# A change to a kernel

A Trainium2 kernel in Tile for eight cores. Each change is traced through the code before it is run; then its result is given, and at the end why.

## The inputs

From the reference program:

~~~python
kernel_name = 'mk_seq_preln_d1_jaxref_r2_0fa339'
~~~

The reference program's inputs, by name, type and shape, before any split over the cores:

~~~text
L0_attn_x: bfloat16 [2, 4096, 512]
L0_attn_ln_gamma: bfloat16 [512]
L0_attn_ln_beta: bfloat16 [512]
L0_attn_W_in: bfloat16 [2048, 512]
L0_attn_conv_w: bfloat16 [1024, 1, 4]
L0_attn_conv_b: bfloat16 [1024]
L0_attn_A_log: bfloat16 [1024, 16]
L0_attn_D_param: bfloat16 [1024]
L0_attn_W_xproj: bfloat16 [33, 1024]
L0_attn_W_dt: bfloat16 [1024, 33]
L0_attn_b_dt: bfloat16 [1024]
L0_attn_W_out: bfloat16 [512, 1024]
L0_ffn_cond: bfloat16 [4, 2048, 256]
L0_ffn_mask: bfloat16 [4, 2048]
L0_ffn_W_shared: bfloat16 [512, 512]
L0_ffn_W_expert: bfloat16 [512, 512]
L0_ffn_W_gate: bfloat16 [512, 7]
L0_ffn_bias: bfloat16 [512]
~~~

## The kernel

This version passes the check below. Parts that the changes do not touch are left out, as marked.

~~~python
from concourse import mybir
import concourse.bass as bass
DT = mybir.dt
ALU = mybir.AluOpType
ACTF = mybir.ActivationFunctionType
AX = mybir.AxisListType
BF = DT.bfloat16
FP = DT.float32
T = 512
NCH = 8
NS = 16
EPS = 1e-5
LIMIT = 9.9
def input_shard_spec():
    return {}
def clamped_layer(tc, ins, out):
    import contextlib
    nc = tc.nc
    V, S, G, PE = nc.vector, nc.scalar, nc.gpsimd, nc.tensor
    x_in = ins["L0_attn_x"]
    xpd = nc.dram_tensor("clamp_xp", [128, 33], FP)
    with contextlib.ExitStack() as es:
        cp = es.enter_context(tc.tile_pool(name="c_const", bufs=1))
        wk = es.enter_context(tc.tile_pool(name="c_wk", bufs=1))
        pm = es.enter_context(tc.psum_pool(name="c_ps", bufs=3))
        def load(shape, src, name):
            t = cp.tile(shape, BF, name=name)
            nc.sync.dma_start(out=t[:], in_=src)
            return t
        def f32(t, shape, name):
            r = cp.tile(shape, FP, name=name)
            V.tensor_copy(out=r[:], in_=t[:])
            return r
        idf = cp.tile([128, 128], FP, name="c_idf")
        G.memset(idf[:], 1.0)
        G.affine_select(out=idf[:], in_=idf[:], pattern=[[-1, 128]], compare_op=ALU.is_equal,
                        fill=0.0, base=0, channel_multiplier=1)
        ident = cp.tile([128, 128], BF, name="c_ident")
        V.tensor_copy(out=ident[:], in_=idf[:])
        mhalf = cp.tile([128, 1], FP, name="c_mhalf")
# ... lines 41 to 50 left out
        A = cp.tile([128, 8, NS], FP, name="c_A")
        S.activation(A[:], al[:], ACTF.Exp)
        V.tensor_scalar(out=A[:], in0=A[:], scalar1=-1.0, scalar2=None, op0=ALU.mult)
        iA = cp.tile([128, 8, NS], FP, name="c_iA")
        V.tensor_scalar(out=iA[:], in0=A[:], scalar1=1e-8, scalar2=None, op0=ALU.add)
        V.reciprocal(out=iA[:], in_=iA[:])
        def transposed(nm, src, rows, cols, name):
# ... lines 58 to 60 left out
            nat = wk.tile([p, nr, cols], BF, name=f"{name}_n", tag="c_nat")
            nc.sync.dma_start(out=nat[:], in_=src.rearrange("(j p) k -> p j k", p=p))
            t = cp.tile([pk, nk, rows], BF, name=name)
            for k in range(nk):
                for j in range(nr):
                    tp = pm.tile([pk, p], BF, name="c_tp", tag="c_tp")
                    PE.transpose(out=tp[:], in_=nat[:, j, k * pk:(k + 1) * pk], identity=ident[0:p, 0:p])
                    V.tensor_copy(out=t[:, k, j * p:(j + 1) * p], in_=tp[:])
            return t
        wiT = transposed("in", ins["L0_attn_W_in"][:], 2048, 512, "c_wiT")
        woT = transposed("out", ins["L0_attn_W_out"][:], 512, 1024, "c_woT")
# ... lines 72 to 75 left out
        h = cp.tile([128, 8, NS], FP, name="c_h")
        xpre = cp.tile([128, 8, 131], FP, name="c_xpre")
        def rows_of(ps_shape, lhs, rhs, n, name):
            ps = pm.tile(ps_shape, FP, name=name, tag="c_mm")
            for k in range(n):
                PE.matmul(ps[:], lhsT=lhs(k), rhs=rhs(k), start=(k == 0), stop=(k == n - 1))
            return ps
        def norm(src, dst, sc, off):
            bst = wk.tile([128, 6], FP, name="c_bst")
            V.bn_stats(out=bst[:], in_=src[:])
            mv = wk.tile([128, 2], FP, name="c_mv")
            V.bn_aggr(out=mv[:], in_=bst[:])
            rs = wk.tile([128, 1], FP, name="c_rs")
            V.tensor_scalar(out=rs[:], in0=mv[:, 1:2], scalar1=sc, scalar2=off, op0=ALU.mult, op1=ALU.add)
            G.tensor_tensor(out=rs[:], in0=rs[:], in1=mhalf[:], op=ALU.pow)
            V.tensor_scalar(out=dst[:], in0=src[:], scalar1=mv[:, 0:1], scalar2=rs[:, 0:1], op0=ALU.subtract, op1=ALU.mult)
        def tile_of_tokens(bb, t0):
            xt = wk.tile([128, 512], BF, name="c_xt")
            nc.sync.dma_start(out=xt[:], in_=x_in[bb, bass.ds(t0, 128), :])
            xn = wk.tile([128, 512], BF, name="c_xn")
            norm(xt, xn, 1.0 + EPS, EPS * EPS)
            xnT = wk.tile([128, 4, 128], BF, name="c_xnT")
            for k in range(4):
                tp = pm.tile([128, 128], BF, name="c_tp", tag="c_tp")
# ... lines 100 to 102 left out
            zs = wk.tile([128, 8, 128], FP, name="c_zs")
            for m in range(16):
                ps = rows_of([128, 128], lambda k: wiT[:, k, m * 128:(m + 1) * 128], lambda k: xnT[:, k, :], 4, "c_pi")
                if m < 8:
                    V.tensor_copy(out=xpre[:, m, 3:131], in_=ps[:])
                else:
                    S.activation(zs[:, m - 8, :], ps[:], ACTF.Silu)
            acc = wk.tile([128, 8, 128], FP, name="c_acc")
# ... lines 111 to 116 left out
            xs = wk.tile([128, 8, 128], BF, name="c_xs")
            S.activation(xs[:], acc[:], ACTF.Silu)
            ps = rows_of([128, 33], lambda k: xs[:, k, :], lambda k: wxT[:, k, :], 8, "c_px")
            xp = wk.tile([128, 33], FP, name="c_xp")
            V.tensor_copy(out=xp[:], in_=ps[:])
            nc.sync.dma_start(out=xpd[:], in_=xp[:])
            bc = wk.tile([128, 128, 33], FP, name="c_bc")
# ... lines 124 to 126 left out
            xpb = wk.tile([33, 128], BF, name="c_xpb")
            V.tensor_copy(out=xpb[:], in_=ps[:])
            dtt = wk.tile([128, 8, 128], FP, name="c_dt")
# ... lines 130 to 133 left out
            y = wk.tile([128, 8, 128], FP, name="c_y")
            W = 16
            for t1 in range(0, 128, W):
                ts = slice(t1, t1 + W)
                a = wk.tile([128, W, 8, NS], FP, name="c_a", bufs=2)
                v = wk.tile([128, W, 8, NS], FP, name="c_v", bufs=2)
                def over(t):
                    return t.unsqueeze(2).to_broadcast([128, W, NS])
                def state(t):
                    return t.unsqueeze(1).to_broadcast([128, W, NS])
                for m in range(8):
                    V.tensor_tensor(out=a[:, :, m, :], in0=over(dtt[:, m, ts]), in1=state(A[:, m, :]), op=ALU.mult)
# ... lines 146 to 151 left out
                for t in range(W):
                    V.tensor_tensor(out=a[:, t], in0=a[:, t], in1=h[:] if t == 0 else v[:, t - 1], op=ALU.mult)
                    V.tensor_tensor(out=v[:, t], in0=v[:, t], in1=a[:, t], op=ALU.add)
                    V.tensor_scalar(out=v[:, t], in0=v[:, t], scalar1=10.0, scalar2=-10.0, op0=ALU.min, op1=ALU.max)
                V.tensor_copy(out=h[:], in_=v[:, W - 1])
                for m in range(8):
                    V.tensor_tensor(out=a[:, :, m, :], in0=v[:, :, m, :], in1=bc[:, ts, 1 + NS:33], op=ALU.mult)
                    V.tensor_reduce(out=y[:, m, ts], in_=a[:, :, m, :], axis=AX.X, op=ALU.add)
            yz = wk.tile([128, 8, 128], BF, name="c_yz")
# ... lines 161 to 165 left out
            x2 = wk.tile([128, 512], FP, name="c_x2")
            V.tensor_tensor(out=x2[:], in0=ps[:], in1=xt[:], op=ALU.add)
            xf = wk.tile([128, 512], BF, name="c_xf")
            norm(x2, xf, 1.0, EPS)
            xfT = wk.tile([128, 4, 128], BF, name="c_xfT")
            for k in range(4):
                tp = pm.tile([128, 128], BF, name="c_tp", tag="c_tp")
# ... lines 173 to 175 left out
            lg = wk.tile([128, 8], FP, name="c_lg")
            V.memset(lg[:], -3.0e38)
            V.tensor_copy(out=lg[:, 0:7], in_=ps[:])
            m8 = wk.tile([128, 8], FP, name="c_m8")
            V.max(out=m8[:], in_=lg[:])
            nm = wk.tile([128, 1], FP, name="c_nm")
            V.tensor_scalar(out=nm[:], in0=m8[:, 0:1], scalar1=-1.0, scalar2=None, op0=ALU.mult)
            e2 = wk.tile([128, 2], FP, name="c_e2")
            S.activation(e2[:], m8[:, 0:2], ACTF.Exp, bias=nm[:])
            den = wk.tile([128, 1], FP, name="c_den")
# ... lines 186 to 188 left out
            ws = wk.tile([128, 1], FP, name="c_ws")
# ... lines 190 to 194 left out
            ot = wk.tile([128, 512], BF, name="c_ot")
# ... lines 196 to 202 left out
def kernel(tc, ins, outs):
    nc = tc.nc
    V, S, G, PE = nc.vector, nc.scalar, nc.gpsimd, nc.tensor
# ... lines 206 to 210 left out
    xgd = [nc.dram_tensor(f"xgd{c}", [8, 128, 512], BF) for c in range(NCH)]
    cd = [nc.dram_tensor(f"cd{c}", [NS, T], BF) for c in range(NCH)]
    og = [nc.dram_tensor(f"og{c}", [8, 128, 512], BF) for c in range(NCH)]
    import contextlib
    fp = tc.tile_pool(name="flag", bufs=1)
    es0 = contextlib.ExitStack()
    flag = es0.enter_context(fp).tile([1, 1], DT.int32, name="flag")
    with contextlib.ExitStack() as es:
        cp = es.enter_context(tc.tile_pool(name="const", bufs=1))
        pers = es.enter_context(tc.tile_pool(name="pers", bufs=1))
        wk = es.enter_context(tc.tile_pool(name="wk", bufs=2))
        sm = es.enter_context(tc.tile_pool(name="sm", bufs=4))
        ap_ = es.enter_context(tc.tile_pool(name="ap", bufs=10))
        gp = es.enter_context(tc.tile_pool(name="gp", bufs=3))
        psw = es.enter_context(tc.psum_pool(name="psw", bufs=3))
        psy = es.enter_context(tc.psum_pool(name="psy", bufs=2))
        psm = es.enter_context(tc.psum_pool(name="psm", bufs=3))
        rvd = [nc.dram_tensor(f"rvd{c}", [128, 8, 256], BF) for c in range(NCH - 1)]
        flags = pers.tile([1, 8, 1], FP, name="flags")
        rlast = pers.tile([128, 8, 256], BF, name="rlast")
        recv = rvd + [rlast]
        xpd = [nc.dram_tensor(f"xpd{c}", [8, 32, T], BF) for c in range(NCH)]
        xpe = [nc.dram_tensor(f"xpe{c}", [8, 1, T], BF) for c in range(NCH)]
        es.enter_context(tc.manual_schedule(engines={mybir.EngineType.PE, mybir.EngineType.Activation,
                                                     mybir.EngineType.DVE, mybir.EngineType.Pool, mybir.EngineType.SP}))
        x0 = [wk.tile([128, 512], BF, name="x0", tag="xt", bufs=4) for j in range(4)]
        win = wk.tile([128, 4, 512], BF, name="win", tag="wnat", bufs=1)
# ... lines 238 to 242 left out
        def load(shape, src, name, eng=None, dt=BF):
            t = cp.tile(shape, dt, name=name)
            (eng or nc.sync).dma_start(out=t[:], in_=src)
            return t
        def own(nm):
            return ins[nm][bass.ds(q * 256, 256)]
        al = load([128, 2, NS], own("L0_attn_A_log").rearrange("(m p) n -> p m n", p=128), "al", nc.scalar)
        xown = [None] * 3
        for c in (1, 2):
            xown[c] = cp.tile([128, 512], BF, name=f"xown{c}")
# ... lines 253 to 257 left out
        wxp = cp.tile([33, 256], BF, name="wxp")
# ... lines 259 to 267 left out
        idf = cp.tile([128, 128], FP, name="idf")
        ident = cp.tile([128, 128], BF, name="ident")
# ... lines 270 to 272 left out
        mhalf = cp.tile([128, 4], FP, name="mhalf")
        V.memset(mhalf[:], -0.5)
        lgs = cp.tile([128, 8], FP, name="lgs")
        V.memset(lgs[:], -3.0e38)
        mone = cp.tile([128, 1], FP, name="mone")
        V.memset(mone[:], -1.0)
        ones1 = cp.tile([1, 128], BF, name="ones1")
        V.memset(ones1[:], 1.0)
        dmat = cp.tile([128, 65], BF, name="dmat")
        V.memset(dmat[:], 0.0)
        V.tensor_copy(out=ident[:], in_=idf[:])
# ... lines 284 to 287 left out
        hm = cp.tile([128, 2], FP, name="hm")
        V.tensor_reduce(out=hm[:], in_=idf[:].rearrange("p (h r) -> p h r", h=2), axis=AX.X, op=ALU.add)
        drep = cp.tile([128, 65, NS], BF, name="drep")
        def ln_tiles(xts, res):
            n = len(xts)
            mv = sm.tile([128, 4, 2], FP, name="mv")
            for i, xt in enumerate(xts):
                bst = sm.tile([128, 6], FP, name="bst")
                V.bn_stats(out=bst[:], in_=xt[:])
                V.bn_aggr(out=mv[:, i, :], in_=bst[:])
            vv = sm.tile([128, 4], FP, name="vv")
            V.tensor_scalar(out=vv[:, 0:n], in0=mv[:, 0:n, 1], scalar1=1.0 + EPS, scalar2=EPS * EPS,
                            op0=ALU.mult, op1=ALU.add)
            rs = sm.tile([128, 4], FP, name="rs")
            G.tensor_tensor(out=rs[:, 0:n], in0=vv[:, 0:n], in1=mhalf[:, 0:n], op=ALU.pow)
            yield
            for i, xt in enumerate(xts):
                xn = wk.tile([128, 512], BF, name="xn")
                V.tensor_scalar(out=xn[:], in0=xt[:], scalar1=mv[:, i, 0:1], scalar2=rs[:, i:i + 1],
                                op0=ALU.subtract, op1=ALU.mult)
                tp = psm.tile([128, 4, 128], BF, name="tp", tag="mm")
# ... lines 309 to 312 left out
        def f32(src, shape, name):
            t = cp.tile(shape, FP, name=name)
            V.tensor_copy(out=t[:], in_=src)
            return t
        A = cp.tile([128, 2, NS], FP, name="A")
        iA = cp.tile([128, 2, NS], FP, name="iA")
        Am = cp.tile([128, 2, NS], FP, name="Am")
        xm = pers.tile([128, NCH, 4], FP, name="xm")
        bTs = pers.tile([128, 4 * NCH, NS], BF, name="bTs")
        iAb = cp.tile([128, 2, NS], BF, name="iAb")
        iAr = cp.tile([128, 2, NS], FP, name="iAr")
        wt = cp.tile([128, 4, 4, 128], BF, name="wt")
        biasx = cp.tile([128, 4], FP, name="biasx")
        cdg = cp.tile([128, 2, 4, 128], BF, name="cdg")
        idg = cp.tile([128, 2, NS, 128], BF, name="idg")
        wxT = cp.tile([128, 2, 33], BF, name="wxT")
        sel = cp.tile([128, 32], BF, name="sel")
        selF = cp.tile([128, 32], FP, name="selF")
        wdBC = cp.tile([128, 2, 128], BF, name="wdBC")
        wd0 = cp.tile([4, 2, 128], BF, name="wd0")
        iAT = cp.tile([NS, 2, 128], BF, name="iAT")
        def prep_in():
            bps = psy.tile([128, 4], FP, name="bps", tag="yp0", bufs=1)
            for k in range(4):
                tp = psm.tile([128, 4, 128], BF, name="tp", tag="mm")
                for m in range(4):
                    PE.transpose(out=tp[:, m, :], in_=win[:, m, k * 128:(k + 1) * 128], identity=ident[:])
                wraw = wk.tile([128, 4, 128], BF, name="wraw", tag="ot", bufs=2)
# ... lines 341 to 347 left out
        def prep_conv():
            for m in range(2):
                for k in range(4):
                    V.tensor_scalar(out=cdg[:, m, k, :], in0=ident[:], scalar1=cwf[:, m, k:k + 1], scalar2=None, op0=ALU.mult)
            tp = psm.tile([128, 2, 34], BF, name="tpx", tag="mm")
            for m in range(2):
                PE.transpose(out=tp[:, m, 0:33], in_=wxp[:, m * 128:(m + 1) * 128], identity=ident[0:33, 0:33])
            V.tensor_copy(out=wxT[:], in_=tp[:, :, 0:33])
        def prep_A():
            S.activation(A[:], al[:], ACTF.Exp)
            V.tensor_scalar(out=A[:], in0=A[:], scalar1=-1.0, scalar2=None, op0=ALU.mult)
            V.tensor_scalar(out=iA[:], in0=A[:], scalar1=1e-8, scalar2=None, op0=ALU.add)
            V.reciprocal(out=iA[:], in_=iA[:])
            V.tensor_scalar(out=Am[:], in0=A[:], scalar1=0.001, scalar2=None, op0=ALU.mult)
            V.tensor_copy(out=iAb[:], in_=iA[:])
            V.tensor_copy(out=iAr[:], in_=iAb[:])
        def prep_x():
            V.tensor_reduce(out=selF[:], in_=idf[:].rearrange("p (r n) -> p n r", n=32), axis=AX.X, op=ALU.add)
            V.tensor_copy(out=sel[:], in_=selF[:])
            rp = wk.tile([128, 2, 132], BF, name="rep", bufs=1)
# ... lines 368 to 371 left out
            for wid, src, dst in ((128, lambda m: rp[:, m, 0:128], wdBC), (4, lambda m: rp[:, m, 128:132], wd0),
                                  (NS, lambda m: iAb[:, m, :], iAT)):
                tp = psm.tile([wid, 2, 128], BF, name="tpw", tag="mm")
# ... lines 375 to 377 left out
        woT = cp.tile([128, 2, 512], BF, name="woT")
        wsT = cp.tile([128, 4, 512], BF, name="wsT")
        weT = cp.tile([128, 4, 512], BF, name="weT")
        carry = [cp.tile([128, NS], BF, name=f"carry{m}") for m in range(2)]
        def late_weights():
            for m in range(2):
                for n in range(NS):
                    G.tensor_scalar(out=idg[:, m, n, :], in0=ident[:], scalar1=iAr[:, m, n:n + 1], scalar2=None, op0=ALU.mult)
        def ffn_weights():
            yield 28
            for m in range(2):
                tp = psm.tile([128, 4, 128], BF, name="tp", tag="mm")
# ... lines 390 to 393 left out
            for i, (nm, dst) in enumerate((("L0_ffn_W_shared", wsT), ("L0_ffn_W_expert", weT))):
                src = wk.tile([128, 4, 512], BF, name="wffn", tag="wnat", bufs=1)
                nc.sync.dma_start(out=src[:], in_=ins[nm][:].rearrange("(j p) k -> p j k", p=128))
                yield 32 + i * 9
                for k in range(4):
                    tp = psm.tile([128, 4, 128], BF, name="tp", tag="mm")
# ... lines 400 to 409 left out
        def fe0(c):
# ... lines 411 to 413 left out
            else:
                xt = wk.tile([128, 512], BF, name="xt", tag="xt", bufs=4)
                nc.sync.dma_start(out=xt[:], in_=x_in[bass.ds(b, 1), bass.ds(q * 128 + c * T, 128), :].rearrange("o p f -> (o p) f"))
            yield 4
            mv = sm.tile([128, 2], FP, name="mv1")
            bst = sm.tile([128, 6], FP, name="bst")
            V.bn_stats(out=bst[:], in_=xt[:])
            yield 5
            V.bn_aggr(out=mv[:], in_=bst[:])
            yield 6
            vv = sm.tile([128, 1], FP, name="vv1")
            V.tensor_scalar(out=vv[:], in0=mv[:, 1:2], scalar1=1.0 + EPS, scalar2=EPS * EPS, op0=ALU.mult, op1=ALU.add)
            rs = sm.tile([128, 1], FP, name="rs1")
            G.tensor_tensor(out=rs[:], in0=vv[:], in1=mhalf[:, 0:1], op=ALU.pow)
            yield 12
            xn = wk.tile([128, 512], BF, name="xn")
            V.tensor_scalar(out=xn[:], in0=xt[:], scalar1=mv[:, 0:1], scalar2=rs[:, 0:1], op0=ALU.subtract, op1=ALU.mult)
            yield 13
            tp = psm.tile([128, 4, 128], BF, name="tp", tag="mm")
# ... lines 433 to 435 left out
            snd = wk.tile([128, 512], BF, name="xsnd", bufs=1)
# ... lines 437 to 440 left out
            xnT = wk.tile([128, 4, 4, 128], BF, name="xnT", bufs=2)
# ... lines 442 to 444 left out
        def in_proj_x(c, f=None):
# ... lines 446 to 448 left out
            xpre = wk.tile([128, 2, T + 3], BF, name="xpre", bufs=2)
            d["xpre"] = xpre
            if c == 0:
                V.memset(xpre[:, :, 0:3], 0.0)
            else:
                S.copy(xpre[:, :, 0:3], st[c - 1]["xpre"][:, :, T:T + 3])
            for m in range(2):
                ps = psm.tile([128, T], FP, name="ps_in", tag="mm")
# ... lines 457 to 461 left out
                if f is not None and m == 0:
                    next(f)
                S.activation(xpre[:, m, 3:T + 3], ps[:], ACTF.Identity, bias=biasx[:, m:m + 1])
        def pre_x(c, fn=ACTF.Identity):
            d = st[c]
            yield 7
            xs = wk.tile([128, 2, T], BF, name="xs", bufs=3)
            d["xs"] = xs
            for m in range(2):
                ps = psm.tile([128, T], FP, name="ps_cv", tag="mm")
# ... lines 472 to 477 left out
        def pre_z(c, fn=ACTF.Identity):
            d = st[c]
            yield 15
            zs = wk.tile([128, 2, T], BF, name="zs", bufs=4)
            d["zs"] = zs
            for m in range(2):
                ps = psm.tile([128, T], FP, name="ps_z", tag="mm")
# ... lines 485 to 490 left out
        def pre_dt(c, fn=ACTF.Identity):
            d = st[c]
            yield 19
            dtt = wk.tile([128, 2, T], FP, name="dtt")
            d["dt"] = dtt
            g, gD = d["g"]
            for m in range(2):
                ps = psm.tile([128, T], FP, name="ps_dt", tag="mm")
                PE.matmul(ps[:], lhsT=wdBC[:, m, :], rhs=g[:], start=True, stop=False)
                PE.matmul(ps[:], lhsT=wd0[:, m, :], rhs=gD[:], start=False, stop=True)
                yield 20 + m
                S.activation(dtt[:, m, :], ps[:], fn, bias=bdtf[:, m:m + 1])
        def act_group(cx, cz, cd_):
# ... lines 504 to 511 left out
            yield 21
            xp = xproj(cx) if cx is not None else None
            if xp is not None:
                next(xp)
                next(xp)
                next(xp)
            if cd_ is not None:
                dtt = st[cd_]["dt"]
# ... lines 520 to 525 left out
        def silu_x(c):
            yield 5
            xs = st[c]["xs"]
            S.activation(xs[:], xs[:], ACTF.Silu)
        def xproj(c):
# ... lines 531 to 533 left out
            ps = psm.tile([33, T], FP, name="ps_xp", tag="mm")
# ... lines 535 to 537 left out
            xpb = wk.tile([33, T], BF, name="xpb", bufs=1)
# ... lines 539 to 544 left out
            g = wk.tile([128, T], BF, name="g")
            gd = wk.tile([4, T], BF, name="gd")
# ... lines 547 to 549 left out
        def x_tr(c):
# ... lines 551 to 553 left out
            tp = psm.tile([128, 4, 2, 128], BF, name="tp_xT", tag="mm")
# ... lines 555 to 558 left out
            xT = wk.tile([128, 2, 4, 2, 128], BF, name="xT", bufs=3)
            S.activation(xT[:, 0], tp[:], ACTF.Copy, scale=hm[:, 0:1])
            if c == 0:
                V.tensor_scalar(out=xT[:, 1], in0=tp[:], scalar1=hm[:, 1:2], scalar2=None, op0=ALU.mult)
            else:
                S.activation(xT[:, 1], tp[:], ACTF.Copy, scale=hm[:, 1:2])
            d["xT"] = xT
        def token_max(c):
            for i in range(4):
                yield 20 + i
                mj = wk.tile([128, 2, 2, 128], BF, name="mj", tag="jk", bufs=1)
                V.tensor_scalar(out=mj[:], in0=st[c]["xT"][:, :, i], scalar1=0.2785, scalar2=None, op0=ALU.max, op1=ALU.max,
                                accum_out=xm[:, c, i:i + 1])
        def fe2(c):
# ... lines 573 to 575 left out
            psc = psm.tile([NS, T], FP, name="ps_c", tag="mm")
            PE.matmul(psc[:], lhsT=sel[:, 16:32], rhs=g[:], start=True, stop=True)
            psb = psm.tile([128, 4, NS], FP, name="ps_bt", tag="mm")
# ... lines 579 to 582 left out
            crow = wk.tile([NS, T], BF, name="crow", bufs=1)
# ... lines 584 to 589 left out
            bl = wk.tile([128, NS], BF, name="bl", bufs=3)
            V.tensor_tensor(out=bl[:], in0=drep[:, 64, :], in1=bT[:, 3, :], op=ALU.mult)
            d["bl"] = bl
            bd = wk.tile([128, 4, 65, NS], BF, name="bd")
# ... lines 594 to 597 left out
        def fe3(c):
# ... lines 599 to 601 left out
            psb2 = psm.tile([NS, T], FP, name="ps_b", tag="mm")
# ... lines 603 to 605 left out
            cbp = wk.tile([NS, T], BF, name="cbp", bufs=1)
            V.tensor_tensor(out=cbp[:], in0=psb2[:], in1=crow[:], op=ALU.mult)
            xg = wk.tile([128, 2, T], BF, name="xg", bufs=3)
            d["xg"] = xg
            yield 23
            for m in range(2):
                ps = psm.tile([128, T], FP, name="ps_g", tag="mm")
# ... lines 613 to 616 left out
        def load_cbc(c, ng):
            t = wk.tile([128, 4, T], BF, name="cbc", bufs=3)
            nc.sync.dma_start(out=t[:].rearrange("p n t -> p (n t)"),
                              in_=cd[c][ng * 4:ng * 4 + 4, :].rearrange("n t -> (n t)").partition_broadcast(128))
            st[c].setdefault("cbc", {})[ng] = t
        SL = [(c, ng, m, k) for c in range(NCH) for ng in range(4) for m in range(2) for k in range(4)]
        NSL = len(SL)
        LA, LW, LAG = 9, 2, 9
        at, wps, gts, cgs = {}, {}, {}, {}
        def emit_a(s):
            c, ng, m, k = SL[s]
            n = ng * 4 + k
            a = ap_.tile([128, T], FP, name="a")
            S.activation(a[:], st[c]["dt"][:, m, :], ACTF.Exp, scale=A[:, m, n:n + 1], bias=Am[:, m, n:n + 1])
            at[s] = a
        def emit_w(s):
# ... lines 633 to 635 left out
            wp = psw.tile([128, T], FP, name="wp")
            for i in range(8):
                w = 65 if i < 7 else 64
                PE.matmul(wp[:, i * 64:i * 64 + w], lhsT=d["xT"][:, i % 2, i // 2, m, :], rhs=d["bd"][:, i // 2, 0:w, n],
                          start=(i == 0), stop=(i == 7 and c == 0), skip_group_check=True)
# ... lines 641 to 646 left out
        def emit_scan(s):
# ... lines 648 to 650 left out
            if k == 0:
                gts[g] = gp.tile([128, 4, T], BF, name="gt")
            gt = gts[g]
            V.tensor_tensor_scan(out=gt[:, k, :], data0=wps.pop(s)[:], data1=at.pop(s)[:],
                                 initial=0.0, op0=ALU.add, op1=ALU.mult)
            if k % 2:
                if k == 1:
                    cgs[g] = gp.tile([128, 4, T], BF, name="cg", bufs=3)
                ks = slice(k - 1, k + 1)
                if c < NCH - 1:
                    G.tensor_copy(out=carry[m][:, n - 1:n + 1], in_=gt[:, ks, T - 1])
                E = V if c == NCH - 1 and ng == 3 and m == 1 else G
                E.tensor_tensor(out=cgs[g][:, ks, :], in0=gt[:, ks, :], in1=st[c]["cbc"][ng][:, ks, :], op=ALU.mult)
        def emit_y(s):
            c, ng, m, k = SL[s]
            n = ng * 4 + k
            d = st[c]
            if n == 0:
                d[("yp", m)] = psy.tile([128, T], FP, name=f"yp{m}", bufs=1)
                if m == 0:
                    d["yz"] = wk.tile([128, 2, T], BF, name="yz")
            yp = d[("yp", m)]
            PE.matmul(yp[:], lhsT=idg[:, m, n, :], rhs=cgs[s // 4][:, k, :], start=(n == 0), stop=False)
            if n == NS - 1:
                PE.matmul(yp[:], lhsT=ident[:], rhs=d["xg"][:, m, :], start=False, stop=True)
                def fin():
                    V.tensor_tensor(out=d["yz"][:, m, :], in0=yp[:], in1=d["zs"][:, m, :], op=ALU.mult)
                later.append([2, fin])
        later = []
        def run_later(all_=False):
            for e in list(later):
                e[0] -= 1
                if e[0] < 0 or all_:
                    later.remove(e)
                    e[1]()
        def be(c):
            d = st[c]
            fast = c >= NCH - 2
            last = c == NCH - 1
            xr = wk.tile([128, 512], BF, name="xr", bufs=2)
            for h in range(2):
                nc.sync.dma_start(out=xr[h * 64:(h + 1) * 64, :], in_=x_in[h, bass.ds(pid * 64 + c * T, 64), :])
            yield 12
            snd = wk.tile([128, 8, 4, 64], BF, name="snd", tag="wnat", bufs=1)
            for j in range(4):
                ps = psm.tile([128, T], FP, name="ps_o", tag="mm")
                for m in range(2):
                    PE.matmul(ps[:], lhsT=woT[:, m, j * 128:(j + 1) * 128], rhs=d["yz"][:, m, :], start=(m == 0), stop=(m == 1))
                yield 13 + j
                (V.tensor_copy if last and j % 2 else S.copy)(snd[:, :, j, :], ps[:].rearrange("p (s t) -> p s t", s=8))
            n = cc.remote_dma_broadcast_einops(recv[c][:], snd[:].rearrange("p s j t -> p s (j t)"), remote_sem=sems[4 * c + 2],
                                               rearrange="R p S f -> S p R f")
            yield 25
            cc.wait_inc(sems[4 * c + 2], n, acquire=[recv[c][:]])
            if last:
                rt = rlast
            else:
                rt = wk.tile([128, 16, 2, 64], BF, name="rt", bufs=1)
                for h in range(2):
                    nc.sync.dma_start(out=rt[:, :, h, :], in_=recv[c][:, h * 4:h * 4 + 4, :].rearrange("p r (j t) -> p (r j) t", j=4))
            yield 29
            ps = psm.tile([128, 512], FP, name="ps_x2", tag="mm")
            PE.matmul(ps[:], lhsT=ident[:], rhs=xr[:], start=True, stop=False, skip_group_check=True)
            for r in range(4):
                for j in range(4):
                    if not last:
                        PE.matmul(ps[:, j * 128:(j + 1) * 128], lhsT=rt[:, r * 4 + j].rearrange("p h t -> p (h t)"), rhs=ident[:],
                                  start=False, stop=(r == 3 and j == 3), skip_group_check=True)
                        continue
                    for h in range(2):
                        PE.matmul(ps[h * 64:(h + 1) * 64, j * 128:(j + 1) * 128], lhsT=rt[:, h * 4 + r, j * 64:(j + 1) * 64], rhs=ident[:],
                                  start=False, stop=(h == 1 and r == 3 and j == 3), skip_group_check=True)
                yield 30 + r
            x2 = wk.tile([128, 512], FP, name="x2", bufs=1)
            SE = V if fast else G
            nmu = sm.tile([128, 1], FP, name="nmu")
            rs = sm.tile([128, 1], FP, name="rs2")
            vv = sm.tile([128, 1], FP, name="vv2")
            xf = wk.tile([128, 512], BF, name="xf", bufs=1)
            yield 34
            if fast:
                bst = sm.tile([128, 6], FP, name="bst")
                mv = sm.tile([128, 2], FP, name="mv1")
                S.copy(x2[:], ps[:])
                V.bn_stats(out=bst[:], in_=ps[:])
                V.bn_aggr(out=mv[:], in_=bst[:])
                V.tensor_scalar(out=vv[:], in0=mv[:, 1:2], scalar1=EPS, scalar2=None, op0=ALU.add)
                G.tensor_tensor(out=rs[:], in0=vv[:], in1=mhalf[:, 0:1], op=ALU.pow)
                V.tensor_scalar(out=xf[:], in0=x2[:], scalar1=mv[:, 0:1], scalar2=rs[:, 0:1], op0=ALU.subtract, op1=ALU.mult)
            else:
                s1 = sm.tile([128, 1], FP, name="s1")
                S.activation(x2[:], ps[:], ACTF.Identity, accum_out=s1[:])
                yield 35
                G.tensor_scalar(out=nmu[:], in0=s1[:], scalar1=-1.0 / 512, scalar2=None, op0=ALU.mult)
                yield 37
                jk = wk.tile([128, 512], BF, name="jk", bufs=1)
                s2 = sm.tile([128, 1], FP, name="s2")
                S.activation(jk[:], x2[:], ACTF.Square, bias=nmu[:], accum_out=s2[:])
                yield 39
                G.tensor_scalar(out=vv[:], in0=s2[:], scalar1=1.0 / 512, scalar2=EPS, op0=ALU.mult, op1=ALU.add)
                G.tensor_tensor(out=rs[:], in0=vv[:], in1=mhalf[:, 0:1], op=ALU.pow)
                G.tensor_scalar(out=xf[:], in0=x2[:], scalar1=nmu[:, 0:1], scalar2=rs[:, 0:1], op0=ALU.add, op1=ALU.mult)
            yield 34 if fast else 42
            tp = psm.tile([128, 4, 128], BF, name="tp", tag="mm")
            for k in range(4):
                PE.transpose(out=tp[:, k, :], in_=xf[:, k * 128:(k + 1) * 128], identity=ident[:])
            yield 34 if fast else 44
            xfT = wk.tile([128, 4, 128], BF, name="xfT", bufs=1)
            S.copy(xfT[:], tp[:])
            yield 35 if fast else 45
            pg = psm.tile([128, 7], FP, name="ps_gate", tag="mm")
            for k in range(4):
                PE.matmul(pg[:], lhsT=xfT[:, k, :], rhs=wg[:, k, :], start=(k == 0), stop=(k == 3))
            yield 36 if fast else 46
            lg = lgs
            S.copy(lg[:, 0:7], pg[:])
            def shared():
                p1 = psm.tile([128, 512], FP, name="ps_sh", tag="mm")
                for k in range(4):
                    PE.matmul(p1[:], lhsT=xfT[:, k, :], rhs=wsT[:, k, :], start=(k == 0), stop=False)
                    if k == 1:
                        yield 37 if fast else 55
                PE.matmul(p1[:], lhsT=ones1[:], rhs=fb[:], start=False, stop=True)
                d["p1"] = p1
            if fast:
                yield from shared()
            else:
                yield 48
            m8 = sm.tile([128, 8], FP, name="m8")
            V.max(out=m8[:], in_=lg[:])
            nm = sm.tile([128, 1], FP, name="nm")
            SE.tensor_scalar(out=nm[:], in0=m8[:, 0:1], scalar1=-1.0, scalar2=None, op0=ALU.mult)
            yield 38 if fast else 50
            e2 = sm.tile([128, 2], FP, name="e2")
            S.activation(e2[:], m8[:, 0:2], ACTF.Exp, bias=nm[:])
            if not fast:
                yield 54
                yield from shared()
                yield 56
            sh = wk.tile([128, 512], FP, name="sh", bufs=1)
            S.copy(sh[:], d["p1"][:])
            yield 38 if fast else 57
            p2 = psm.tile([128, 512], FP, name="ps_ex", tag="mm")
            for k in range(4):
                PE.matmul(p2[:], lhsT=xfT[:, k, :], rhs=weT[:, k, :], start=(k == 0), stop=(k == 3))
                if k == 1:
                    yield 39 if fast else 58
            yield 40 if fast else 59
            den = sm.tile([128, 1], FP, name="den")
            SE.tensor_tensor(out=den[:], in0=e2[:, 0:1], in1=e2[:, 1:2], op=ALU.add)
            if fast:
                V.reciprocal(out=den[:], in_=den[:])
            else:
                G.tensor_tensor(out=den[:], in0=den[:], in1=mone[:], op=ALU.pow)
            ew = sm.tile([128, 2], FP, name="ew")
            SE.tensor_scalar(out=ew[:], in0=e2[:], scalar1=den[:, 0:1], scalar2=None, op0=ALU.mult)
            wsum = sm.tile([128, 1], FP, name="wsum")
            SE.tensor_tensor(out=wsum[:], in0=ew[:, 0:1], in1=ew[:, 1:2], op=ALU.add)
            SE.tensor_tensor(out=sh[:], in0=sh[:], in1=x2[:], op=ALU.add)
            yield 41 if fast else 64
            ot = wk.tile([128, 512], BF, name="ot")
            V.scalar_tensor_tensor(out=ot[:], in0=p2[:], scalar=wsum[:, 0:1], in1=sh[:], op0=ALU.mult, op1=ALU.add)
            n = cc.remote_dma_broadcast_einops(og[c][:], ot[:], remote_sem=sems[4 * c + 3], repeat="R p f -> S R p f")
            yield 47 if fast else 69
            cc.wait_inc(sems[4 * c + 3], n, acquire=[og[c][:]])
            for h in range(2):
                nc.sync.dma_start(out=out[h, c * T:(c + 1) * T, :].rearrange("(r p) f -> r p f", r=8),
                                  in_=og[c][:, h * 64:(h + 1) * 64, :])
        def run(g):
            for _ in g:
                pass
        xnT0 = wk.tile([128, 4, 4, 128], BF, name="xnT", bufs=2)
        ln0 = ln_tiles(x0, [xnT0[:, j].rearrange("p a b -> p (a b)") for j in range(4)])
        st[0]["xnT"] = xnT0
        f1 = fe0(1)
        f2 = fe0(2)
        next(ln0)
        prep_A()
        gamf = f32(gam[:], [128, 4], "gamf")
        for k in range(4):
            next(f1)
        cwf = f32(cw[:], [128, 2, 4], "cwf")
        cbf = f32(cb[:], [128, 2], "cbf")
        pi = prep_in()
        for k in range(4):
            next(pi)
            next(ln0)
        run(pi)
        run(ln0)
        next(f1)
        next(f1)
        run(in_proj_x(0, f1))
        prep_conv()
        run(pre_x(0, ACTF.Silu))
        bdtf = f32(bdt[:], [128, 2], "bdtf")
        dpf = f32(dp[:], [128, 2], "dpf")
        for k in range(4):
            next(f2)
        prep_x()
        V.tensor_copy(out=drep[:], in_=dmat[:].unsqueeze(2).to_broadcast([128, 65, NS]))
        xp0 = xproj(0)
        for k in range(3):
            next(xp0)
        late_weights()
        run(f1)
        run(pre_z(0, ACTF.Silu))
        next(f2)
        next(f2)
        run(x_tr(0))
        run(xp0)
        fe20 = fe2(0)
        for k in range(3):
            next(fe20)
        next(f2)
        next(fe20)
        dt0 = pre_dt(0, ACTF.Softplus)
        for k in range(3):
            next(dt0)
        run(fe20)
        run(dt0)
        st[0]["dtok"] = True
        ip1 = in_proj_x(1)
        for k in range(5):
            next(ip1)
        for ng in range(3):
            load_cbc(0, ng)
        run(f2)
        streams = []
        def step(s):
            for e in list(streams):
                while e[0] <= s:
                    try:
                        e[0] = e[2] + next(e[1])
                    except StopIteration:
                        streams.remove(e)
                        break
        def start(g, base):
            streams.append([base + next(g), g, base])
        def bound():
            yield 2
            tp = psm.tile([NS, 2, 128], FP, name="ps_ia", tag="mm")
            for m in range(2):
                PE.transpose(out=tp[:, m, :], in_=iA[:, m, :], identity=idf[:])
            yield 3
            im = sm.tile([NS, 1], FP, name="im")
            V.tensor_reduce(out=im[:], in_=tp[:].rearrange("p a b -> p (a b)"), axis=AX.X, op=ALU.min)
            dg = sm.tile([NS, NS], FP, name="dg")
            V.tensor_scalar(out=dg[:], in0=idf[0:NS, 0:NS], scalar1=im[:, 0:1], scalar2=-1.0, op0=ALU.mult, op1=ALU.mult)
            o16 = sm.tile([NS, 128], FP, name="o16", bufs=1)
            V.memset(o16[:], 1.0)
            yield 4
            pr = psm.tile([128, NS], FP, name="ps_ir", tag="mm")
            PE.matmul(pr[:], lhsT=o16[:], rhs=dg[:], start=True, stop=True)
            yield 5
            ir = sm.tile([128, NS], FP, name="ir", bufs=1)
            V.tensor_copy(out=ir[:], in_=pr[:])
            bm = sm.tile([128, NCH, 4], FP, name="bm", bufs=1)
            ba = wk.tile([128, NCH * 4, NS], BF, name="ba", tag="jk", bufs=1)
            G.tensor_tensor(out=ba[:], in0=bTs[:], in1=ir[:].unsqueeze(1).to_broadcast([128, NCH * 4, NS]), op=ALU.mult)
            yield 10
            V.tensor_reduce(out=bm[:].rearrange("p a b -> p (a b)"), in_=ba[:], axis=AX.X, op=ALU.max, apply_absolute_value=True)
            V.tensor_tensor(out=bm[:], in0=bm[:], in1=xm[:], op=ALU.mult)
            mx = sm.tile([128, 1], FP, name="mx")
            V.tensor_reduce(out=mx[:], in_=bm[:].rearrange("p a b -> p (a b)"), axis=AX.X, op=ALU.max)
            yield 15
            tq = psm.tile([1, 128], FP, name="ps_mx", tag="mm")
            PE.transpose(out=tq[:], in_=mx[:], identity=idf[:])
            yield 16
            m1 = sm.tile([1, 1], FP, name="m1")
            V.tensor_reduce(out=m1[:], in_=tq[:], axis=AX.X, op=ALU.max)
            n = cc.remote_dma_broadcast_einops(flags[:], m1[:], remote_sem=sems[4 * NCH], repeat="R p f -> S p R f")
            yield 22
            cc.wait_inc(sems[4 * NCH], n, acquire=[flags[:]])
            V.tensor_reduce(out=m1[:], in_=flags[:].rearrange("p r f -> p (r f)"), axis=AX.X, op=ALU.max)
            V.tensor_scalar(out=flag[:], in0=m1[:], scalar1=LIMIT, scalar2=None, op0=ALU.is_gt)
        next_a = next_w = 0
        for c in range(NCH):
            B = c * 32
            o = [6] + [0] * 9
            if c == 0:
                streams.append([0, ip1, 0])
                start(fe3(0), -18)
                start(pre_x(1), -7)
                start(silu_x(1), 0)
                start(xproj(1), -14)
                start(pre_z(1), -3)
                start(token_max(0), 0)
                o = [16, 9, 2, 1, 1, -1, 2, 3, 2, 6]
            if c + 1 < NCH:
                start(fe2(c + 1), B + o[0])
                start(x_tr(c + 1), B + o[1])
                start(token_max(c + 1), B + o[1])
            if c + 2 < NCH:
                start(in_proj_x(c + 2), B + o[2])
                start(pre_x(c + 2), B + o[3])
                start(pre_z(c + 2), B + o[4])
            if c + 1 < NCH:
                start(pre_dt(c + 1), B + o[5])
                zz = [cz for cz in ((1, 2) if c == 0 else (c + 2,)) if cz < NCH]
                start(act_group(c + 2 if c + 2 < NCH else None, zz, c + 1), B + o[6])
                start(fe3(c + 1), B + o[7])
            if c + 3 < NCH:
                start(fe0(c + 3), B + o[9])
            if c == 0:
                start(ffn_weights(), B)
            if c > 0:
                start(be(c - 1), B)
            if c == NCH - 1:
                start(bound(), B)
                be_last = be(NCH - 1)
                next(be_last)
            for j in range(32):
                s = B + j
                while next_w < NSL and next_w <= s + LW and (next_w // 32 == c or j >= 32 - LW):
                    emit_w(next_w)
                    next_w += 1
                while next_a < NSL and next_a <= s + min(LA, 2 + s // 2) and "dtok" in st[SL[next_a][0]] and not hold[0]:
                    emit_a(next_a)
                    next_a += 1
                step(s)
                emit_scan(s)
                run_later()
                if j % 8 == 6 and s > 8:
                    nxt = c * 4 + j // 8 + 2
                    if nxt < NCH * 4:
                        load_cbc(nxt // 4, nxt % 4)
                if s >= LAG:
                    emit_y(s - LAG)
        for s in range(NSL - LAG, NSL):
            emit_y(s)
            run_later(True)
            step(NSL + s - NSL + LAG)
        step(10 ** 6)
        run(be_last)
    doubt = nc.values_load(flag[:], min_val=0, max_val=1)
    es0.close()
    with tc.If(doubt != 0):
        clamped_layer(tc, ins, out)
~~~

## The check

Each version is built for the chip and then run in the instruction-level simulator with its race detector on. The run must end, and the outputs must be finite and agree with the reference within bounds. A version can fail by a data race, a semaphore race, a deadlock, NaN or inf, wrong values, a read of memory that it has not written, or a refusal by the build. The simulator fills memory that was never written with NaN and refuses most reads of bytes that still belong to an earlier tile. Tile gives a tile its slot at its first write; tiles of one tag take their slots in the order in which the code first writes them, while other ready work may be reordered; a deadlock over slots is found when the kernel is built.

## Change 1, to the kernel above

~~~diff
--- before.py
+++ after.py
@@ -700,7 +700,7 @@
                 (V.tensor_copy if last and j % 2 else S.copy)(snd[:, :, j, :], ps[:].rearrange("p (s t) -> p s t", s=8))
             n = cc.remote_dma_broadcast_einops(recv[c][:], snd[:].rearrange("p s j t -> p s (j t)"), remote_sem=sems[4 * c + 2],
                                                rearrange="R p S f -> S p R f")
-            yield 25
+            yield 21 if fast else 25
             cc.wait_inc(sems[4 * c + 2], n, acquire=[recv[c][:]])
             if last:
                 rt = rlast
@@ -708,7 +708,7 @@
                 rt = wk.tile([128, 16, 2, 64], BF, name="rt", bufs=1)
                 for h in range(2):
                     nc.sync.dma_start(out=rt[:, :, h, :], in_=recv[c][:, h * 4:h * 4 + 4, :].rearrange("p r (j t) -> p (r j) t", j=4))
-            yield 29
+            yield 23 if fast else 29
             ps = psm.tile([128, 512], FP, name="ps_x2", tag="mm")
             PE.matmul(ps[:], lhsT=ident[:], rhs=xr[:], start=True, stop=False, skip_group_check=True)
             for r in range(4):
@@ -720,19 +720,19 @@
                     for h in range(2):
                         PE.matmul(ps[h * 64:(h + 1) * 64, j * 128:(j + 1) * 128], lhsT=rt[:, h * 4 + r, j * 64:(j + 1) * 64], rhs=ident[:],
                                   start=False, stop=(h == 1 and r == 3 and j == 3), skip_group_check=True)
-                yield 30 + r
+                yield (24 + r // 2 if fast else 30 + r)
             x2 = wk.tile([128, 512], FP, name="x2", bufs=1)
             SE = V if fast else G
             nmu = sm.tile([128, 1], FP, name="nmu")
             rs = sm.tile([128, 1], FP, name="rs2")
             vv = sm.tile([128, 1], FP, name="vv2")
             xf = wk.tile([128, 512], BF, name="xf", bufs=1)
-            yield 34
+            yield 26 if fast else 34
             if fast:
                 bst = sm.tile([128, 6], FP, name="bst")
                 mv = sm.tile([128, 2], FP, name="mv1")
+                V.bn_stats(out=bst[:], in_=ps[:])
                 S.copy(x2[:], ps[:])
-                V.bn_stats(out=bst[:], in_=ps[:])
                 V.bn_aggr(out=mv[:], in_=bst[:])
                 V.tensor_scalar(out=vv[:], in0=mv[:, 1:2], scalar1=EPS, scalar2=None, op0=ALU.add)
                 G.tensor_tensor(out=rs[:], in0=vv[:], in1=mhalf[:, 0:1], op=ALU.pow)
@@ -750,18 +750,18 @@
                 G.tensor_scalar(out=vv[:], in0=s2[:], scalar1=1.0 / 512, scalar2=EPS, op0=ALU.mult, op1=ALU.add)
                 G.tensor_tensor(out=rs[:], in0=vv[:], in1=mhalf[:, 0:1], op=ALU.pow)
                 G.tensor_scalar(out=xf[:], in0=x2[:], scalar1=nmu[:, 0:1], scalar2=rs[:, 0:1], op0=ALU.add, op1=ALU.mult)
-            yield 34 if fast else 42
+            yield 27 if fast else 42
             tp = psm.tile([128, 4, 128], BF, name="tp", tag="mm")
             for k in range(4):
                 PE.transpose(out=tp[:, k, :], in_=xf[:, k * 128:(k + 1) * 128], identity=ident[:])
-            yield 34 if fast else 44
+            yield 28 if fast else 44
             xfT = wk.tile([128, 4, 128], BF, name="xfT", bufs=1)
             S.copy(xfT[:], tp[:])
-            yield 35 if fast else 45
+            yield 29 if fast else 45
             pg = psm.tile([128, 7], FP, name="ps_gate", tag="mm")
             for k in range(4):
                 PE.matmul(pg[:], lhsT=xfT[:, k, :], rhs=wg[:, k, :], start=(k == 0), stop=(k == 3))
-            yield 36 if fast else 46
+            yield 29 if fast else 46
             lg = lgs
             S.copy(lg[:, 0:7], pg[:])
             def shared():
@@ -769,7 +769,7 @@
                 for k in range(4):
                     PE.matmul(p1[:], lhsT=xfT[:, k, :], rhs=wsT[:, k, :], start=(k == 0), stop=False)
                     if k == 1:
-                        yield 37 if fast else 55
+                        yield 30 if fast else 55
                 PE.matmul(p1[:], lhsT=ones1[:], rhs=fb[:], start=False, stop=True)
                 d["p1"] = p1
             if fast:
@@ -780,7 +780,7 @@
             V.max(out=m8[:], in_=lg[:])
             nm = sm.tile([128, 1], FP, name="nm")
             SE.tensor_scalar(out=nm[:], in0=m8[:, 0:1], scalar1=-1.0, scalar2=None, op0=ALU.mult)
-            yield 38 if fast else 50
+            yield 31 if fast else 50
             e2 = sm.tile([128, 2], FP, name="e2")
             S.activation(e2[:], m8[:, 0:2], ACTF.Exp, bias=nm[:])
             if not fast:
@@ -789,13 +789,13 @@
                 yield 56
             sh = wk.tile([128, 512], FP, name="sh", bufs=1)
             S.copy(sh[:], d["p1"][:])
-            yield 38 if fast else 57
+            yield 31 if fast else 57
             p2 = psm.tile([128, 512], FP, name="ps_ex", tag="mm")
             for k in range(4):
                 PE.matmul(p2[:], lhsT=xfT[:, k, :], rhs=weT[:, k, :], start=(k == 0), stop=(k == 3))
                 if k == 1:
-                    yield 39 if fast else 58
-            yield 40 if fast else 59
+                    yield 31 if fast else 58
+            yield 32 if fast else 59
             den = sm.tile([128, 1], FP, name="den")
             SE.tensor_tensor(out=den[:], in0=e2[:, 0:1], in1=e2[:, 1:2], op=ALU.add)
             if fast:
@@ -807,11 +807,11 @@
             wsum = sm.tile([128, 1], FP, name="wsum")
             SE.tensor_tensor(out=wsum[:], in0=ew[:, 0:1], in1=ew[:, 1:2], op=ALU.add)
             SE.tensor_tensor(out=sh[:], in0=sh[:], in1=x2[:], op=ALU.add)
-            yield 41 if fast else 64
+            yield 32 if fast else 64
             ot = wk.tile([128, 512], BF, name="ot")
             V.scalar_tensor_tensor(out=ot[:], in0=p2[:], scalar=wsum[:, 0:1], in1=sh[:], op0=ALU.mult, op1=ALU.add)
             n = cc.remote_dma_broadcast_einops(og[c][:], ot[:], remote_sem=sems[4 * c + 3], repeat="R p f -> S R p f")
-            yield 47 if fast else 69
+            yield 36 if fast else 69
             cc.wait_inc(sems[4 * c + 3], n, acquire=[og[c][:]])
             for h in range(2):
                 nc.sync.dma_start(out=out[h, c * T:(c + 1) * T, :].rearrange("(r p) f -> r p f", r=8),
@@ -923,7 +923,7 @@
             cc.wait_inc(sems[4 * NCH], n, acquire=[flags[:]])
             V.tensor_reduce(out=m1[:], in_=flags[:].rearrange("p r f -> p (r f)"), axis=AX.X, op=ALU.max)
             V.tensor_scalar(out=flag[:], in0=m1[:], scalar1=LIMIT, scalar2=None, op0=ALU.is_gt)
-        next_a = next_w = 0
+        next_a = next_w = next_y = 0
         for c in range(NCH):
             B = c * 32
             o = [6] + [0] * 9
@@ -974,12 +974,15 @@
                     nxt = c * 4 + j // 8 + 2
                     if nxt < NCH * 4:
                         load_cbc(nxt // 4, nxt % 4)
-                if s >= LAG:
-                    emit_y(s - LAG)
-        for s in range(NSL - LAG, NSL):
-            emit_y(s)
+                while next_y <= s - max(LAG - max(0, s - NSL + 18) // 3, 4):
+                    emit_y(next_y)
+                    next_y += 1
+        while next_y < NSL:
+            emit_y(next_y)
+            next_y += 1
             run_later(True)
-            step(NSL + s - NSL + LAG)
+        for k in range(5):
+            next(be_last)
         step(10 ** 6)
         run(be_last)
     doubt = nc.values_load(flag[:], min_val=0, max_val=1)
~~~

### Trace

1. The hunks in order.
   - Hunks 1–9 (`be`): for `fast` chunks (c = 6, 7) the yields after the send move earlier: 21, 23, 24–25, 26, 27, 28, 29, 29, 30, 31, 31, 31, 32, 32, 36. They touch `rt`, `ps_x2`, `x2`, `xf`, `xfT`, `sh`, `ot`, the three banks of tag "mm" and `sems[4c+2]`, `sems[4c+3]`.
   - In the `if fast` block, `V.bn_stats` now precedes `S.copy(x2[:], ps[:])`.
   - `next_y = 0` is added beside `next_a`, `next_w`.
   - In the loop, `emit_y(s - LAG)` becomes a `while` with a shrinking lag.
   - In the tail, the per-slice `step(...)` is gone, and `for k in range(5): next(be_last)` comes before `step(10 ** 6)`.

2. Does the new `emit_y` loop keep its producers ahead?
   - s = 8: 8 - 9 = -1, nothing. s = 9: y = 0. Up to s = 240 the lag is 9, as before.
   - s = 241: (241 - 238)//3 = 1, lag 8, so y = 232 and 233.
   - s = 255: 17//3 = 5, lag max(4, 4) = 4, so y reaches 251. The tail emits 252–255.
   - `emit_scan(s)` precedes it and writes the `cgs` pair at odd k. Slice y ≤ s - 4 has its pair written by y + 1 ≤ s - 3. Each slice is emitted once, in order, which settles the producers.

3. Are `yp` and `yz` of chunk 7 complete before `be_last` uses them? Slice 251 ends m = 0 and slice 255 ends m = 1. Both `fin` calls are flushed by `run_later(True)` in the tail's four trips, before the `next` calls. Chunk 7's `yp1` opens at y = 228, s = 237, while chunk 6's `fin` for m = 1 ran at s = 235. Nothing is read early.

4. Which `be_last` pieces do the five `next` calls emit? One `next` at c = 7 stopped at `yield 12`. Five more stop at 13, 14, 15, 16 and 21. So all four `ps_o` tiles, the four copies into `snd` and the send are now issued before `step(10 ** 6)`. With `last` true, j = 0, 2 use `S.copy` and j = 1, 3 use `V.tensor_copy`.

5. What is still unfinished when the loop ends? The last call is `step(255)`.
   - `be(5)` has base 192 and is not fast (c >= 6 is). Its late pieces fall at 54→246, 55→247, 56→248 (`sh` written), 57→249 (`p2` opened), 58→250, 59→251, 64→256 and 69→261. The piece after `yield 64`, `V.scalar_tensor_tensor(out=ot[:], in0=p2[:], ..., in1=sh[:], ...)`, is not emitted in the loop.
   - `be(6)` has base 224: 21→245, 23→247, 26→250, 27→251, 28→252, 29→253, 30→254, 31→255, 32→256.
   - `bound` ends at 224 + 22 = 246.
   So `be(5)` and `be(6)` now overlap on tiles with `bufs=1`.

6. `x2`, `bufs=1`: does `be(6)` block there? It writes `x2` on ScalarE at step 250; `be(5)` last reads its own at step 251 in the Pool add `sh += x2`. Queued before that add on Pool is `be(6)`'s `rs` pow. It needs `vv`, from `bn_stats` and `bn_aggr` on `ps`, which stand ahead of the blocked `xf` op on VectorE and, with the swap, need no `x2`. `emit_scan(250)` has k = 2 and gives Pool nothing. `be(5)`'s `e2` and `sh` were issued at 242 and 248. Pool therefore proceeds and frees `x2`. The overlap costs a stall only.

7. `sh`, `bufs=1`: who frees it for `be(6)`? At step 255 the piece after `yield 31` emits `S.copy(sh[:], d["p1"][:])`. The first write of `be(6)`'s `sh` needs `be(5)`'s slot. That slot's last reader is `be(5)`'s `ot` instruction on VectorE (step 5), emitted only in `step(10 ** 6)`. ScalarE stalls at this copy until that VectorE instruction runs.

8. Can that VectorE instruction run? The kernel enters `tc.manual_schedule` over PE, Activation, DVE, Pool and SP, so each keeps its code order; the Trainium skill on PSUM calls the ScalarE and VectorE queues strict FIFO. On VectorE, the five `next` calls put `V.tensor_copy(snd[:, :, 1, :], ...)` and j = 3 ahead of `be(5)`'s `ot`. The j = 1 copy needs `ps_o` j = 1 from TensorE.

9. Does TensorE have a bank for `ps_o`? Tag "mm" has `bufs=3`.
   - `be(5)`'s `p2`: opened at 249, held until its `ot`.
   - `be(6)`'s `p1`: opened at 253, held until the `sh` copy that stalls in step 7.
   - `be(6)`'s `p2`: opened at 255 in the same step, after `pg` was freed by the `lgs` copy; held until `be(6)`'s own `ot` at 256, also in `step(10 ** 6)`.
   All three are taken when `ps_o` j = 0 asks for one.

10. The chain closes: `ps_o` j = 0 waits for a bank; `p1` would free one only after ScalarE's `sh` copy; that waits for `be(5)`'s `ot`; that stands behind the j = 1 `snd` copy on VectorE; that waits for `ps_o` j = 1, behind j = 0 on TensorE. The other banks are freed by the two `ot` instructions, both behind the same copy. Even with a bank for j = 0, its ScalarE copy sits behind the stalled `sh` copy, so j = 1 would still lack one.

11. Did the replaced tail have this? It called `step(256)` in its first trip, emitting `be(5)`'s `ot` before `be(6)`'s `sh` copy at 38→262, and `be_last` came after `step(10 ** 6)`. Both orders are reversed here.

12. Remaining places. Only `be(6)` uses `rt` among fast chunks; its load at 245 follows `be(5)`'s matmuls, which ended by 192 + 33. `snd` of `be(7)` reuses "wnat" after `be(6)`'s send at 240. `bn_stats` and `S.copy` both read the `ps_x2` bank from two engines; the Trainium skill on PSUM says even two reads of a bank collide, and the language's bank tracking orders same-bank pairs of two engines. The unseen lines of `emit_scan` and `emit_w` do not enter the chain.

13. Weighing: the slot cycle through `sh`, the three "mm" banks and the VectorE order follows from printed lines and arises on every schedule that keeps each engine's order. No race or wrong value is met earlier. The forecast is a deadlock over slots, expected when the kernel is built.

Verdict before the run: it deadlocks (chance of passing: 4 in 100).

### Result

The version deadlocked.

~~~text
concourse.bass_interp.DeadlockException: Deadlock detected!
Tile sh_6503 (needed by I-6504, InstTensorCopy from kernel.py::791) is waiting for a slot of tag 'sh' (without tag= or offset=, a tile's tag is its name) of pool 'wk' (bufs=1); all of that tag's slots are held by sh_6360.
Tile ps_o_6522 (needed by I-6523, InstMatmult from kernel.py::698) is waiting for a slot of tag 'mm' of pool 'psm' (bufs=3); all of that tag's slots are held by ps_ex_6384, ps_ex_6505, ps_sh_6484.
If the tiles on a line above must be live at the same time, raise bufs= for their tag or give some of them another tag.
Core 0, ins I-6524, InstMatmult from kernel.py::698 deadlocked waiting for instruction I-6523, InstMatmult from kernel.py::698 to start in instruction I-6524
Core 0, ins I-6525, InstTensorCopy from kernel.py::700 deadlocked waiting for instruction I-6524, InstMatmult from kernel.py::698 to complete in instruction I-6525
Core 0, ins I-6525, InstTensorCopy from kernel.py::700 deadlocked waiting for instruction I-6504, InstTensorCopy from kernel.py::791 to start in instruction I-6525
Core 0, ins I-6527, InstMatmult from kernel.py::698 deadlocked waiting for instruction I-6523, InstMatmult from kernel.py::698 to start in instruction I-6527
Core 0, ins I-6529, InstTensorCopy from kernel.py::700 deadlocked waiting for instruction I-6528, InstMatmult from kernel.py::698 to complete in instruction I-6529
Core 0, ins I-6531, InstMatmult from kernel.py::698 deadlocked waiting for instruction I-6528, InstMatmult 
~~~

## Trying a fix

Steps 7 to 10 found this. sh_6503 is `be(6)`'s `sh`, and sh_6360 is `be(5)`'s; ps_o_6522 is `be_last`'s j = 0 tile. ps_ex_6384, ps_sh_6484 and ps_ex_6505 are step 9's banks. Both pending `ot` pieces must precede the five `next` calls.

~~~diff
--- before.py
+++ after.py
@@ -982,4 +982,5 @@
             next_y += 1
             run_later(True)
+        step(NSL)
         for k in range(5):
             next(be_last)
~~~

`step(NSL)` runs pieces due by 256: `be(5)`, earlier in `streams`, emits its `ot`, freeing `sh` and one bank; then `be(6)` emits its `ot`. ScalarE's waiting copy frees `p1`, so all three banks return before `ps_o` needs them. Next calls of both come at 261 and 260. The new order of sends uses separate semaphores and buffers. The remaining risk is a second fault in left-out lines or in the last chunk, which seems small. Chance of passing: 88 in 100.

The patched version passed the check.

The run confirms that emitting the `ot` pieces before the five `next` calls cures the fault for the check; the patched version was not run on a chip. "Both pending `ot` pieces must precede" is too strong: `be(5)`'s alone frees `sh`, its bank and, through the `sh` copy, `p1`. The new tail calls stay, but chunk 7's `snd` copies and send now follow both `ot` pieces, later in the code than the change had put them.

## Why change 1 failed

The rule is the check's: a tile takes its slot at its first write, so while every slot of its tag is held, that write waits for an old holder's last reader. Under `tc.manual_schedule` each listed engine keeps its code order, so the reader must not stand behind work that itself waits, directly or through other engines, for the new write.

Before the change, the first trip of the tail called `step(256)`, ahead of `be(6)`'s `sh` copy at 262, and `be_last`, beyond its first `next`, ran only after `step(10 ** 6)`.

On a chip. The build stops while the instructions are being ordered, so no program exists and nothing reaches a chip.

The trace in hindsight. Steps 7 to 10 decided it. The message names the tiles and slot holders they give; that `be(5)`'s `ot` stands behind the j = 1 copy on VectorE is read from the code, and the patched run agrees.

Step 1 miscounts: "Hunks 1–9 (`be`)"; the `be` hunks of that diff are 1–8, hunk 9 holds `next_y = 0` and hunk 10 the loop and tail. Nothing rests on it.

Recounted and right: 232 and 233 at s = 241, 251 at s = 255, the stops at 13, 14, 15, 16 and 21, and 248, 249, 255 and 256.

The message shows engine order for ScalarE as step 8 took it: I-6525, the `snd` copy of j = 0, waits for I-6504, the `sh` copy, to start. The printed part ends before it shows the same for VectorE. Step 6's stall on `x2` agrees with the message, which lists no `x2`. The patched version keeps the overlap that step 6 describes and passed. Step 12 left unseen lines out of the chain, rightly.

To carry over. When a hand-scheduled stream is moved earlier, or its tail is issued before the remaining steps, list for each single-slot tile and full PSUM tag the last reader of the old holder, and check that nothing ahead of it on its own in-order engine waits, directly or through other engines, for that slot.
